# A change to a kernel

A Trainium2 kernel in raw Bass. Each change is traced through the code before it is run; then its result is given, and at the end why.

## The inputs

From the reference program:

~~~python
kernel_name = 'mk_rec_standalone_d1_rec_r8_85f9b7'
~~~

The reference program's inputs, by name, type and shape:

~~~text
r_sequence_ids: int32 [2048, 200]
r_retrieved_indices: int32 [2048, 50]
L0_rec_item_embeddings: float32 [12500, 512]
L0_rec_W_rec: float32 [512, 512]
L0_rec_b_rec: float32 [512]
L0_rec_gate_W: float32 [512, 1024]
L0_rec_gate_b: float32 [512]
L0_rec_proj_W: float32 [12500, 512]
L0_rec_proj_b: float32 [12500]
~~~

## The kernel

This version passes the check below. Parts that the changes do not touch are left out, as marked.

~~~python
from collections import deque
from contextlib import ExitStack
import concourse.bass as bass
from concourse import mybir
F32 = mybir.dt.float32
F16 = mybir.dt.float16
I32 = mybir.dt.int32
U8 = mybir.dt.uint8
ALU = mybir.AluOpType
ACT = mybir.ActivationFunctionType
AX = mybir.AxisListType
P = 128
G = 512
KH = 4
H = 512
QUAD = 4
UNIT = 8
RING = 6
# ... lines 19 to 22 left out
LANES = 2
LANE = 4
# ... lines 25 to 28 left out
ROW_SLOTS = 3
BANKS = 5
COUNT_BANKS = 3
# ... lines 32 to 42 stand in the diff
        self.seq_len, self.top_k = seq_len, top_k
        self.users, self.items, self.hidden = users, items, hidden
        self.low_seq = seq_len - P
        self.chunks = -(-items // P)
        self.pairs = self.chunks // 2
        self.groups = users // G
        self.blocks = users // P
        self.quads = G // QUAD
        self.units = G // UNIT
        self.width = next(n for n in range(512, 0, -1) if items % n == 0)
        self.strips = items // self.width
# ... lines 54 to 56 left out
        assert self.groups == 4 and self.rounds * SLOT == top_k
        assert self.items + self.copies - 1 <= self.chunks * P
        self.place_batches()
    def quads_by(self, i, half=1):
# ... lines 61 to 63 left out
    def place_batches(self):
# ... lines 65 to 74 left out
        done = 0
# ... lines 76 to 97 left out
def pooling_program(nc, pl, ids, ret_ids, emb, w_rec_t, b_rec, w_gate_t, b_gate, proj_t, proj_b,
                    emb_parts, pool_dram, ret_dram, out):
    NQ, NP, NG, NB, K = pl.chunks, pl.pairs, pl.groups, pl.blocks, pl.top_k
    NS, W = pl.strips, pl.width
    GROUP_BLOCKS = G // P
# ... lines 103 to 106 left out
        return sum(1 for turn, j in STEPS if turn <= t)
    def group_of_step(t, j):
        return j // GROUP_BLOCKS if t < NS else t // NS + 1
    with ExitStack() as scope:
        def sem(name):
            return scope.enter_context(nc.semaphore(name))
        def sb(name, shape, dt):
            return scope.enter_context(nc.sbuf_tensor(name, shape, dt))
        counts = sb("counts", [P, 2 * NQ * G], U8)
        ring = sb("ring", [P, RING * 2 * 2 * H], F16)
        mid = sb("mid", [P, STAGE * 4096 + CVT * 2048], U8)
        keys = sb("keys", [P, 12288 + 2 * 8 * NQ * 2 * 2], U8)
        row_hots_t = sb("row_hots", [P, 2 * 8 * P * 2], F16)
# ... lines 120 to 124 left out
        ones_f = sb("ones_f", [P, P], F32)
        identity = sb("identity", [P, P], F32)
        b_rec_t = sb("b_rec_t", [P, KH], F32)
        b_gate_t = sb("b_gate_t", [P, KH], F32)
        norm = sb("norm", [P, NORM], F32)
        small = sb("small", [P, 4], F32)
        expo = sb("expo", [P, 1], I32)
# ... lines 132 to 134 left out
        strip_sq = sb("strip_sq", [P, NS], F32)
        strip_scale = sb("strip_scale", [P, NS], F32)
        strip_unscale = sb("strip_unscale", [P, NS], F32)
        out_scale = sb("out_scale", [P, 2, 2], F32)
        def part_of(tile, at, bytes_, dt):
            return tile[:, at:at + bytes_].bitcast(dt)
        counts_v = counts[:].rearrange("p (t c u) -> p t c u", t=2, c=NQ)
        ring_v = ring[:].rearrange("p (s c t h) -> p s c t h", s=RING, c=2, t=2)
        stage = part_of(mid, 0, STAGE * 4096, F32).rearrange("p (s c h) -> p s c h", s=STAGE, c=2)
        cvt = part_of(mid, STAGE * 4096, CVT * 2048, F16).rearrange("p (s c u) -> p s c u", s=CVT, c=2)
        pool_out = part_of(mid, 0, 8192, F32).rearrange("p (m u) -> p m u", m=KH)
        raw = part_of(keys, 0, 4096, I32)
        chunk_of = part_of(keys, 4096, 4096, F32)
        clamped = part_of(keys, 4096, 4096, I32)
        row_key = part_of(keys, 8192, 2048, F16)
# ... lines 150 to 155 stand in the diff
        scratch_at = side + 3 * NORM_CHUNKS * H * 4
        wrapped = part_of(counts, scratch_at, NB * K * 4, F32)
        chunk_i = part_of(counts, scratch_at + NB * K * 4, NB * K * 4, I32)
# ... lines 159 to 170 stand in the diff
        parts_at = side + 2 * SW * 4
        strip_parts = part_of(counts, parts_at, 2 * 2 * SW * 2, F16).rearrange("p (s t k w) -> p s t k w", s=2, t=2, k=KH)
        square_junk = part_of(counts, parts_at, 2 * SW * 4, F32).rearrange("p (s k w) -> p s k w", s=2, k=KH)
        bias_at = parts_at + 2 * 2 * SW * 2
        bias = part_of(counts, bias_at, 2 * W * 4, F32).rearrange("p (s w) -> p s w", s=2)
        strip_pairs = -(-(2 * SW * 4) // (2 * G))
        bias_pairs = -(-(bias_at + 2 * W * 4 - side) // (2 * G))
# ... lines 178 to 180 left out
        slots.append(part_of(mid, 8192, 4096, F32).rearrange("p (a h) -> p a h", a=SLOT))
        slots += [part_of(counts, slots_at + 4096 * a, 4096, F32).rearrange("p (a h) -> p a h", a=SLOT) for a in range(3)]
        assert slots_at + 3 * 4096 <= 2 * NQ * G
        rows = ring[:, 0:ROW_SLOTS * ROWS * W * 2].bitcast(F32).rearrange("p (s v w) -> p s v w", s=ROW_SLOTS, v=ROWS)
        fused = [part_of(area, 0, 2 * KH * 2 * G * 2, F16).rearrange("p (t k u) -> p t k u", t=2, k=KH)
                 for area in (keys, mid)]
        pooled_ps = scope.enter_context(nc.psum_tensor("pooled_ps", [P, KH, 512], F32))
        count_ps = scope.enter_context(nc.psum_tensor("count_ps", [P, COUNT_BANKS, 512], F32))
        spare_ps = scope.enter_context(nc.psum_tensor("spare_ps", [P, 512], F32))
        dense_ps = [count_ps[:, 0], count_ps[:, 1]]
# ... lines 191 to 223 left out
        biases_in = sem("biases_in")
        rec_in = sem("rec_in")
        gate_in = sem("gate_in")
        pool_in = sem("pool_in")
# ... lines 228 to 233 stand in the diff
        fused_summed = sem("fused_summed")
        fused_scaled = sem("fused_scaled")
        fused_high = sem("fused_high")
        fused_low = sem("fused_low")
# ... lines 238 to 241 left out
        strip_scaled = sem("strip_scaled")
# ... lines 243 to 247 left out
        def wait_pair(eng, p):
            g, i = divmod(p, NP)
            if i == NP - 1:
                eng.wait_ge(pooled_done, KH * (g + 1))
# ... lines 252 to 274 left out
        def _(sp):
            def load_ids(g):
                if g > 0:
                    sp.wait_ge(ids_ready, g)
                sp.dma_start(raw, ids[:, g]).then_inc(ids_in, 16)
            def load_stage(i):
                sp.dma_start(stage[:, i % STAGE], table[:, 2 * i:2 * i + 2]).then_inc(stage_in[i % STAGE], 16)
            def store_parts(i):
                sp.wait_ge(low_made, i + 1)
                sp.dma_start(parts[:, 2 * i:2 * i + 2], ring_v[:, i % RING]).then_inc(ring_stored[i % RING], 16)
            def load_parts(p):
                i = p % NP
                wait_pair(sp, p - RING)
                if p - RING < NP:
                    sp.wait_ge(ring_stored[p % RING], 16 * ((p - RING) // RING + 1))
                sp.wait_ge(ring_stored[i % RING], 16 * (i // RING + 1))
                sp.dma_start(ring_v[:, p % RING], parts[:, 2 * i:2 * i + 2]).then_inc(ring_in[p % RING], 16)
            def store_pool(g):
                sp.wait_ge(pooled_moved, KH * (g + 1))
                sp.dma_start(pool_dram[g], pool_out).then_inc(pool_stored, 16)
# ... lines 295 to 301 stand in the diff
                if t >= 2:
                    sp.wait_ge(strip_low, t - 1)
                sp.dma_start(strip[:, t % 2], proj[:, :, c * W:(c + 1) * W]).then_inc(strip_in[t % 2], 16)
            def load_bias(t):
                c = t % NS
                if t >= 2:
                    sp.wait_ge(logits_moved, ended(t - 2))
                sp.dma_start(bias[:, t % 2], proj_b.rearrange("(a n) -> a n", a=1)[:, c * W:(c + 1) * W]
                             .broadcast_to((P, W))).then_inc(bias_in[t % 2], 16)
            load_ids(0)
            sp.dma_start(ret_rows[:], ret_ids).then_inc(ret_ids_in, 16)
            sp.dma_start(b_rec_t[:], b_rec).then_inc(biases_in, 16)
            sp.dma_start(b_gate_t[:], b_gate).then_inc(biases_in, 16)
            for n in range(NORM):
                if n >= 3:
                    sp.wait_ge(norm_squared, n - 2)
# ... lines 318 to 329 left out
            for g in range(1, NG):
                for i in range(NP):
                    load_parts(g * NP + i)
                    if i == 12:
                        store_pool(g - 1)
# ... lines 335 to 347 stand in the diff
                            load_strip(0)
                            load_strip(1)
            sp.wait_ge(cvt_made, (NG - 1) * NP + bias_pairs)
            load_bias(0)
            load_pool(2)
            store_pool(NG - 1)
# ... lines 354 to 360 stand in the diff
        @block0.gpsimd
        def _(pool):
            source = emb.rearrange("p (c h) -> (p c) h", h=H)
            def column(block, n):
                return bass.IndirectOffsetOnAxis(ret_rows[:, block * K + n:block * K + n + 1], 0)
            def gather_batch(block, r):
                group = pl.group_of[block, r]
                event = pl.freed_by[block, r]
                if event is not None:
                    kind = event[0]
                    if kind == "low":
                        pool.wait_ge(low_made, NP)
                    elif kind == "cvt":
                        pool.wait_ge(cvt_made, NG * NP)
# ... lines 375 to 388 left out
            def gather_lane(block, turn):
                lane = block if block < LANES else 0
                for n in range(turn * LANE, min(turn * LANE + LANE, K)):
                    a = n % LANE
                    to, landed = gathered[:, lane * LANE + a], sum_in[lane][a]
                    if turn == 0:
                        pool.indirect_dma_start(to, None, source, column(block, n)).then_inc(landed, 16)
                    else:
                        pool.wait_ge(landed, lane_landed(block, a) - 16 * len(range(a, K, LANE)) + 16 * turn)
                        pool.indirect_dma_start(to, None, source, column(block, n), compute_op=ALU.add).then_inc(landed, 16)
# ... lines 399 to 415 left out
            def load_ret(g):
                assert stored >= 4 * g + 4
                for block in range(4 * g, 4 * g + 4):
                    wait_ret_stored(pool, block)
# ... lines 420 to 426 stand in the diff
                if index == 3:
                    store_lane(0)
# ... lines 429 to 459 left out
        def _(dve):
# ... lines 461 to 489 left out
            def split_low(i):
                dve.wait_ge(high_made, i + 1)
                dve.scalar_tensor_tensor(ring_v[:, i % RING, :, 1, :], stage[:, i % STAGE], small[:, 1:2],
                                         ring_v[:, i % RING, :, 0, :], ALU.mult, ALU.subtract).then_inc(low_made, 1)
# ... lines 494 to 502 left out
            def move_pooled(g):
                if g > 0:
                    dve.wait_ge(pool_stored, 16 * g)
                for m in range(KH):
                    dve.wait_ge(pooled_done, KH * g + m + 1)
                    dve.tensor_tensor(pool_out[:, m], pooled_ps[:, m], recip[:], ALU.mult).then_inc(pooled_moved, 1)
            def finish_lane(block):
                at = (block if block < LANES else 0) * LANE
                for a in range(LANE):
                    dve.wait_ge(sum_in[at // LANE][a], lane_landed(block, a))
                dve.tensor_tensor(gathered[:, at:at + 2], gathered[:, at:at + 2], gathered[:, at + 2:at + 4], ALU.add)
                dve.drain()
                dve.tensor_tensor(gathered[:, at], gathered[:, at], gathered[:, at + 1], ALU.add).then_inc(lane_made, 1)
# ... lines 516 to 527 left out
            def mix(g):
                dve.wait_ge(dense_moved, 12 * (g + 1))
# ... lines 530 to 533 left out
                dve.drain().then_inc(gate_used, 1)
                dve.tensor_tensor(user_t, user_t, ret_t, ALU.add).then_inc(fused_made, 1)
            def scale_fused(g):
# ... lines 537 to 540 left out
                dve.drain().then_inc(fused_scaled, 1)
            def fused_part(g, part):
                return fused[g // 2][:, part, :, (g % 2) * G:(g % 2 + 1) * G]
            def low_fused(g):
                dve.wait_ge(fused_high, g + 1)
                dve.scalar_tensor_tensor(fused_part(g, 1), user_t, fused_scale[:, g:g + 1], fused_part(g, 0),
                                         ALU.mult, ALU.subtract).then_inc(fused_low, 1)
            def scale_strip(c):
                dve.wait_ge(strip_summed, c + 1)
                dve.drain()
                scale_from_squares(dve, spare_ps[:, c % 2:c % 2 + 1], expo[:], strip_scale[:, c:c + 1],
                                   strip_unscale[:, c:c + 1])
                dve.drain().then_inc(strip_scaled, 1)
            def low_strip(t):
                c = t % NS
                dve.wait_ge(strip_high, t + 1)
                dve.scalar_tensor_tensor(strip_parts[:, t % 2, 1], strip[:, t % 2], strip_scale[:, c:c + 1],
                                         strip_parts[:, t % 2, 0], ALU.mult, ALU.subtract).then_inc(strip_low, 1)
            def scale_out(t):
                c = t % NS
                first, last = (0, 2) if t < NS else (t // NS + 1, t // NS + 2)
# ... lines 562 to 574 stand in the diff
            dve.tensor_scalar(last_row_i, last_row_i, pl.copies - 1, None, ALU.bitwise_and)
            dve.drain()
            dve.tensor_scalar(last_row, last_row_i, float(pl.items - 1), None, ALU.add)
# ... lines 578 to 580 left out
            def make_ret_rows(first, last):
                at = slice(first * K, last * K)
                dve.tensor_scalar(wrapped[:, at], ret_rows[:, at], 0.0, float(pl.items), ALU.is_lt, ALU.mult)
                dve.drain()
                dve.tensor_tensor(wrapped[:, at], wrapped[:, at], ret_rows[:, at], ALU.add)
                dve.drain()
                dve.tensor_scalar(ret_rows[:, at], wrapped[:, at], 0.0, last_row, ALU.max, ALU.min)
# ... lines 588 to 611 left out
            for g in range(NG):
# ... lines 613 to 616 left out
                for i in range(NP):
# ... lines 618 to 623 left out
                    if g + 1 < NG:
# ... lines 625 to 627 left out
                    if g == 0 and i + 3 < NP:
                        split_low(i + 3)
                    before = adds_by_pass(g, i - 1) if i > 0 else adds_by_pass(g - 1, NP - 1)
# ... lines 631 to 638 stand in the diff
                if g + 2 < NG:
                    prepare_ids(g + 2)
                    make_hots((g + 2) * pl.units)
                    make_hots((g + 2) * pl.units + 1)
            move_pooled(NG - 1)
# ... lines 644 to 646 left out
            for n, (t, j) in enumerate(STEPS):
# ... lines 648 to 653 left out
                dve.scalar_tensor_tensor(rows[:, r % ROW_SLOTS, v], logit_ps[n % BANKS][:, 0:W],
                                         out_scale[:, t % 2, j // GROUP_BLOCKS:j // GROUP_BLOCKS + 1], bias[:, t % 2],
                                         ALU.mult, ALU.add).then_inc(logits_moved, 1)
                if j == 1 and t + 1 < NS:
                    scale_strip(t + 1)
                if j == (3 if t < NS else 1) and t + 1 < TURNS:
                    low_strip(t + 1)
                    if (t + 1) % NS > 0:
                        scale_out(t + 1)
# ... lines 663 to 669 stand in the diff
                    dve.drain()
        @block0.scalar
        def _(act):
            def move_quad(q):
                g, k = divmod(q, pl.quads)
                act.wait_ge(quad_counted, q + 1)
                act.activation(counts_v[:, g % 2, :, k * QUAD:(k + 1) * QUAD],
                               count_ps[:, q % COUNT_BANKS, 0:QUAD * NQ].rearrange("p (u c) -> p c u", u=QUAD),
                               ACT.Copy).then_inc(quad_moved, 1)
            def square_norm(n):
                act.wait_ge(norm_in[n % 3], 16 * (n // 3 + 1))
                act.activation(norm_stage[:, n % 3], norm_stage[:, n % 3], ACT.Square, accum_out=norm[:, n:n + 1])\
                    .then_inc(norm_squared, 1)
            def split_high(i):
# ... lines 684 to 687 left out
                act.activation(ring_v[:, i % RING, :, 0, :], stage[:, i % STAGE], ACT.Copy, scale=small[:, 1:2])\
                    .then_inc(high_made, 1)
            def widen(p):
                g, i = divmod(p, NP)
                if i == 0:
                    act.wait_ge(quad_moved, (g + 1) * pl.quads)
# ... lines 694 to 716 stand in the diff
            def high_fused(g):
                act.wait_ge(fused_scaled, g + 1)
                if g == 0:
                    act.wait_ge(quad_counted, NG * pl.quads)
                    act.wait_ge(present_counted, NG)
                if g == 2:
                    act.wait_ge(pool_stored, 16 * NG)
# ... lines 724 to 737 stand in the diff
                if c >= 2:
                    act.wait_ge(logits_made, ended(c - 2))
                act.activation(square_junk[:, c % 2], strip[:, c % 2], ACT.Square, accum_out=strip_sq[:, c:c + 1])\
                    .then_inc(strip_squared, 1)
            def high_strip(t):
                c = t % NS
                act.wait_ge(strip_in[t % 2], 16 * (t // 2 + 1))
                act.wait_ge(strip_scaled, c + 1)
                if t >= 2:
                    act.wait_ge(logits_made, ended(t - 2))
                act.activation(strip_parts[:, t % 2, 0], strip[:, t % 2], ACT.Copy, scale=strip_scale[:, c:c + 1])\
                    .then_inc(strip_high, 1)
            def store_rows(r):
                t, j = STEPS[r * ROWS]
                c = t % NS
                first = group_of_step(t, j) * GROUP_BLOCKS
# ... lines 754 to 771 left out
            for g in range(NG):
                moved = 0
                for i in range(NP):
# ... lines 775 to 777 left out
                    if g + 1 < NG:
# ... lines 779 to 781 left out
                        if g == 0 and i + 3 < NP:
                            split_high(i + 3)
                        if i == NP - 1:
# ... lines 785 to 791 stand in the diff
                            act.wait_ge(cvt_made, NP * (NG - 1) + i)
                            high_strip(0)
# ... lines 794 to 800 stand in the diff
                    store_rows(n // ROWS - 1)
            store_rows(LAST // ROWS - 1)
# ... lines 803 to 805 left out
        def _(pe):
            def count_present(g):
# ... lines 808 to 810 left out
                asked = present[:].rearrange("p (k t v) -> p k t v", t=2, v=2)
                for part in range(2):
                    last = pe.matmul(spare_ps[:].rearrange("p (k v) -> p k v", v=2), ones_h[:], asked[:, :, part, :],
                                     start=(part == 0), stop=(part == 1))
                last.then_inc(present_counted, 1)
            def count_quad(q):
# ... lines 817 to 820 left out
                for u in range(QUAD):
                    pair, v = divmod(q % 2 * QUAD + u, 2)
                    to = count_ps[:, q % COUNT_BANKS, u * NQ:(u + 1) * NQ]
                    for part in range(2):
                        last = pe.matmul(to, row_hots[:, slot, pair * 2 + part, :, v],
                                         chunk_hots[:, slot, pair * 2 + part, :, v],
                                         start=(part == 0), stop=(part == 1))
                last.then_inc(quad_counted, 1)
            def pool_half(g, i, half):
# ... lines 830 to 836 left out
                for m in range(half * KH // 2, (half + 1) * KH // 2):
                    if i == 0 and g > 0:
                        pe.wait_ge(pooled_moved, KH * (g - 1) + m + 1)
                    for c in range(2):
                        for part in range(2):
                            last = pe.matmul(pooled_ps[:, m], ring_v[:, p % RING, c, part, m * P:(m + 1) * P],
                                             cvt[:, p % CVT, c], start=(i == 0 and c == 0 and part == 0),
                                             stop=(i == NP - 1 and c == 1 and part == 1))
                    if i == NP - 1:
# ... lines 846 to 895 stand in the diff
            def make_logits(n):
                t, j = STEPS[n]
# ... lines 898 to 900 left out
                if j % GROUP_BLOCKS == 0:
                    pe.wait_ge(fused_low, g + 1)
                if n == 0:
                    pe.wait_ge(pooled_moved, KH * NG)
# ... lines 905 to 907 left out
                for k in range(KH):
                    for at, (f, w) in enumerate(((0, 0), (0, 1), (1, 0))):
                        last = pe.matmul(logit_ps[n % BANKS][:, 0:W], fused[g // 2][:, f, k, at_user:at_user + P],
                                         strip_parts[:, t % 2, w, k, :],
                                         start=(k == 0 and at == 0), stop=(k == KH - 1 and at == 2))
                last.then_inc(logits_made, 1)
            pe.wait_ge(consts_made, 1)
            count_present(0)
            for q in range(pl.quads):
                count_quad(q)
                if q == 108:
                    pe.wait_ge(norm_squared, NORM)
                    pe.matmul(pooled_ps[:, 0, 0:NORM], ones_f[:], norm[:], start=True, stop=True)\
                        .then_inc(norm_summed, 1)
            for g in range(NG):
                counted = 0
                for i in range(NP):
                    if g == 0 and i == 0:
                        pe.wait_ge(scale_made, 1)
                    if g + 1 < NG and i == 10:
                        count_present(g + 1)
                    for half in range(2):
                        while g + 1 < NG and counted < pl.quads_by(i, half):
                            count_quad((g + 1) * pl.quads + counted)
# ... lines 932 to 945 stand in the diff
    dve.tensor_scalar(expo, expo, float(EXP_BIAS + 2), None, ALU.add)
    dve.drain()
    dve.tensor_scalar(expo, expo, 1, None, ALU.logical_shift_right)
    dve.drain()
    dve.tensor_scalar(expo, expo, -1.0, float(2 * EXP_BIAS + F16_TOP + 1), ALU.mult, ALU.add)
    dve.drain()
    dve.tensor_scalar(expo, expo, float(2 * EXP_BIAS - 1), None, ALU.min)
    dve.drain()
    dve.tensor_scalar(scale.bitcast(I32), expo, 23, None, ALU.logical_shift_left)
    dve.drain()
    dve.tensor_scalar(expo, expo, -1.0, float(2 * EXP_BIAS), ALU.mult, ALU.add)
    dve.drain()
    dve.tensor_scalar(unscale.bitcast(I32), expo, 23, None, ALU.logical_shift_left)
def kernel(r_sequence_ids, r_retrieved_indices, L0_rec_item_embeddings, L0_rec_W_rec, L0_rec_b_rec,
# ... lines 960 to 965 left out
    items, hidden = table.shape
# ... lines 967 to 993 left out
~~~

## The check

Each version is built for the chip and then run in the instruction-level simulator with its race detector on. The run must end, and the outputs must be finite and agree with the reference within bounds. A version can fail by a data race, a semaphore race, a deadlock, NaN or inf, wrong values, a read of memory that it has not written, or a refusal by the build. The simulator fills memory that was never written with NaN and refuses most reads of bytes that still belong to an earlier tile.

## Change 1, to the kernel above

~~~diff
--- before.py
+++ after.py
@@ -32,11 +32,23 @@
 ABSENT = 512.0
 F16_TOP = 14
 EXP_BIAS = 127
-PIECES_PASS = {0: (7, 8, 9, 10, 11, 12, 13, 14, 15, 16, 17, 18), 1: (28, 29, 30, 31, 33, 34, 35, 36, 37, 38, 39, 40)}
-PIECES_LOGITS = {2: (100, 102, 104, 106, 112, 113, 114, 115, 117, 119, 121, 123),
-                 3: (160, 162, 164, 166, 256, 257, 258, 259, 261, 263, 265, 267)}
-MIX_PASS, SUM_PASS, LOW_PASS = {0: 20, 1: 42}, {0: 23, 1: 45}, {0: 24, 1: 46}
-MIX_LOGITS, SUM_LOGITS, LOW_LOGITS = {2: 125, 3: 270}, {2: 130, 3: 275}, {2: 132, 3: 277}
+USER, TURN, GATE = range(3)
+FIRST_TURN = [(kind, m) for kind in (TURN, USER, GATE) for m in range(KH)]
+FIRST_USER = [(kind, m) for kind in (USER, TURN, GATE) for m in range(KH)]
+ORDER = {0: FIRST_TURN, 1: FIRST_TURN, 2: FIRST_USER, 3: FIRST_USER}
+PASS = {
+    0: dict(pool=10, pieces=(8, 9, 10, 11, 12, 13, 14, 15, 21, 22, 23, 24), square=16, sum=17, high=18, low=19,
+            mix=26, fsum=28, flow=29),
+    1: dict(pool=32, pieces=(33, 33, 34, 34, 35, 35, 36, 36, 42, 43, 44, 45), square=37, sum=38, high=39, low=40,
+            mix=46, fsum=48, flow=48),
+}
+LOGITS = {
+    2: dict(pool=96, pieces=(100, 102, 104, 106, 112, 113, 114, 115, 124, 126, 128, 130), square=117, sum=119, high=120,
+            low=122, mix=132, fsum=137, flow=139),
+    3: dict(pool=150, pieces=(152, 154, 156, 158, 256, 257, 258, 259, 268, 270, 272, 274), square=261, sum=263, high=264,
+            low=266, mix=276, fsum=281, flow=283),
+}
+WEIGHTS = dict(square=(3, 4), sum=5, high=(6, 7), low=(6, 7))
 ADDS_PASS = (0, 26, 52, 126)
 class Plan:
     def __init__(self, seq_len, top_k, users, items, hidden):
@@ -150,6 +162,7 @@
         chunk_key = part_of(keys, 10240, 2048, F16)
         chunk_hots = part_of(keys, 12288, 2 * 8 * NQ * 4, F16).rearrange("p (s k c v) -> p s k c v", s=2, k=8, v=2)
         row_hots = row_hots_t[:].rearrange("p (s k c v) -> p s k c v", s=2, k=8, v=2)
+        ret_high_t = sb("ret_high_part", [P, KH * G], F16)
         present = sb("present", [P, 2 * G], F16)
         side = 2 * NQ * G // 2
         norm_stage = part_of(counts, side, 3 * NORM_CHUNKS * H * 4, F32).rearrange("p (s n) -> p s n", s=3)
@@ -159,12 +172,27 @@
         columns_i = part_of(counts, scratch_at + 2 * NB * K * 4, P * 4, I32)
         last_row_i = part_of(counts, scratch_at + 2 * NB * K * 4 + P * 4, 4, I32)
         last_row = part_of(counts, scratch_at + 2 * NB * K * 4 + P * 4 + 4, 4, F32)
-        w_rec = part_of(counts, 0, 8192, F32).rearrange("p (k n) -> p k n", k=KH)
-        w_gate = part_of(counts, 8192, 16384, F32).rearrange("p (k n) -> p k n", k=2 * KH)
-        pool_t = part_of(counts, 24576, 8192, F32).rearrange("p (k u) -> p k u", k=KH)
-        gate_t = pool_t
+        w_rec = part_of(counts, 0, 8192, F16).rearrange("p (t k n) -> p t k n", t=2, k=KH)
+        w_gate = part_of(counts, 8192, 16384, F16).rearrange("p (t k n) -> p t k n", t=2, k=2 * KH)
+        pool_t = part_of(counts, 32768, 8192, F32).rearrange("p (k u) -> p k u", k=KH)
+        gate_t = row_hots_t[:].bitcast(F32).rearrange("p (k u) -> p k u", k=KH)
         user_t = part_of(counts, 32768, 8192, F32).rearrange("p (k u) -> p k u", k=KH)
         ret_t = part_of(counts, 40960, 8192, F32).rearrange("p (k u) -> p k u", k=KH)
+        user_parts = part_of(counts, 24576, 8192, F16).rearrange("p (t k u) -> p t k u", t=2, k=KH)
+        pool_parts = user_parts
+        user_junk = part_of(counts, 24576, 8192, F32).rearrange("p (k u) -> p k u", k=KH)
+        ret_high = ret_high_t[:].rearrange("p (k u) -> p k u", k=KH)
+        ret_low = [present[:].rearrange("p (k u) -> p k u", k=KH // 2),
+                   part_of(keys, 16384, 2048, F16).rearrange("p (k u) -> p k u", k=KH // 2)]
+        ret_junk = gate_t
+        few = part_of(keys, 16384 + 2048, 128, F32)
+        weight_sq, weight_scale, weight_unscale = few[:, 0:2], few[:, 2:4], few[:, 4:6]
+        user_unscale = few[:, 6:7]
+        both_sq, both_scale, gate_unscale = few[:, 8:16], few[:, 16:20], few[:, 20:24]
+        raw_rec = part_of(counts, 24576, 8192, F32).rearrange("p (k n) -> p k n", k=KH)
+        raw_gate = part_of(counts, 32768, 16384, F32).rearrange("p (k n) -> p k n", k=2 * KH)
+        w_rec_junk = part_of(counts, 0, 8192, F32).rearrange("p (k n) -> p k n", k=KH)
+        w_gate_junk = part_of(counts, 8192, 16384, F32).rearrange("p (k n) -> p k n", k=2 * KH)
         ret_raw = row_hots_t[:].bitcast(F32).rearrange("p (b h) -> p b h", b=4)
         SW = KH * W
         strip = part_of(counts, side, 2 * SW * 4, F32).rearrange("p (s k w) -> p s k w", s=2, k=KH)
@@ -228,6 +256,18 @@
         raw_in = sem("raw_in")
         dense_made = sem("dense_made")
         dense_moved = sem("dense_moved")
+        weight_squared = sem("weight_squared")
+        weight_summed = sem("weight_summed")
+        weight_scaled = sem("weight_scaled")
+        weight_high = sem("weight_high")
+        weight_low = sem("weight_low")
+        pool_high = sem("pool_high")
+        pool_low = sem("pool_low")
+        both_squared = sem("both_squared")
+        both_summed = sem("both_summed")
+        both_scaled = sem("both_scaled")
+        both_high = sem("both_high")
+        both_low = sem("both_low")
         gate_used = sem("gate_used")
         fused_made = sem("fused_made")
         fused_squared = sem("fused_squared")
@@ -295,7 +335,9 @@
             def load_pool(g):
                 sp.wait_ge(pool_stored, 16 * (g + 1))
                 if g > 0:
-                    sp.wait_ge(gate_used, g)
+                    sp.wait_ge(fused_low, g)
+                else:
+                    sp.wait_ge(weight_low, 2)
                 sp.dma_start(pool_t, pool_dram[g]).then_inc(pool_in, 16)
             def load_strip(t):
                 c = t % NS
@@ -335,13 +377,13 @@
                     if i == 20 and g == 1:
                         load_ids(3)
                     if g == NG - 1:
-                        if i == 5:
+                        if i == 4:
                             sp.wait_ge(cvt_made, (NG - 1) * NP)
-                            sp.dma_start(w_rec, w_rec_t.rearrange("(k p) n -> p k n", p=P)).then_inc(rec_in, 16)
+                            sp.dma_start(raw_rec, w_rec_t.rearrange("(k p) n -> p k n", p=P)).then_inc(rec_in, 16)
+                            sp.dma_start(raw_gate, w_gate_t.rearrange("(k p) n -> p k n", p=P)).then_inc(gate_in, 16)
+                        if i == 14:
                             load_pool(0)
-                        if i == 8:
-                            sp.dma_start(w_gate, w_gate_t.rearrange("(k p) n -> p k n", p=P)).then_inc(gate_in, 16)
-                        if i == 29:
+                        if i == 35:
                             load_pool(1)
                         if i == 34:
                             sp.wait_ge(cvt_made, (NG - 1) * NP + strip_pairs)
@@ -354,7 +396,7 @@
             for t in range(TURNS):
                 if t + 2 < TURNS:
                     load_strip(t + 2)
-                if t == 17:
+                if t == 18:
                     load_pool(3)
                 if t + 1 < TURNS:
                     load_bias(t + 1)
@@ -420,7 +462,7 @@
                 if g == 0:
                     pool.wait_ge(quad_counted, NG * pl.quads)
                 else:
-                    pool.wait_ge(dense_made, 12 * (g - 1) + 8)
+                    pool.wait_ge(gate_used, g)
                 pool.dma_start(ret_raw, ret_dram[:, 4 * g:4 * g + 4]).then_inc(raw_in, 16)
             stored = SUMMED
             for index, (block, r) in enumerate(pl.batches):
@@ -562,13 +604,60 @@
                 dve.drain()
                 dve.tensor_scalar(out_scale[:, t % 2, 0:last - first], fused_unscale[:, first:last],
                                   strip_unscale[:, c:c + 1], None, ALU.mult)
-            def dense_step(at, mix_at, sum_at, low_at):
-                for g in range(NG):
-                    if mix_at.get(g) == at:
+            def scale_weights():
+                dve.wait_ge(weight_summed, 1)
+                for w in range(2):
+                    dve.drain()
+                    scale_from_squares(dve, spare_ps[:, 8 + w:9 + w], expo[:], weight_scale[:, w:w + 1],
+                                       weight_unscale[:, w:w + 1])
+                dve.drain()
+                dve.tensor_scalar(user_unscale, weight_unscale[:, 0:1], small[:, 2:3], None, ALU.mult)
+                dve.drain().then_inc(weight_scaled, 1)
+            def low_weight(w):
+                raw_w, parts_w = ((raw_rec, w_rec), (raw_gate, w_gate))[w]
+                dve.wait_ge(weight_high, w + 1)
+                dve.scalar_tensor_tensor(parts_w[:, 1], raw_w, weight_scale[:, w:w + 1], parts_w[:, 0],
+                                         ALU.mult, ALU.subtract).then_inc(weight_low, 1)
+            def low_pool(g):
+                dve.wait_ge(pool_high, g + 1)
+                dve.scalar_tensor_tensor(pool_parts[:, 1], pool_t, small[:, 1:2], pool_parts[:, 0],
+                                         ALU.mult, ALU.subtract).then_inc(pool_low, 1)
+            def scale_both(g):
+                dve.wait_ge(both_summed, g + 1)
+                dve.drain()
+                scale_from_squares(dve, spare_ps[:, 10 + g:11 + g], expo[:], both_scale[:, g:g + 1],
+                                   gate_unscale[:, g:g + 1])
+                dve.drain()
+                dve.tensor_scalar(gate_unscale[:, g:g + 1], gate_unscale[:, g:g + 1], weight_unscale[:, 1:2], None, ALU.mult)
+                dve.drain().then_inc(both_scaled, 1)
+            def low_both(g):
+                dve.wait_ge(both_high, 2 * g + 1)
+                dve.scalar_tensor_tensor(user_parts[:, 1], user_t, both_scale[:, g:g + 1], user_parts[:, 0],
+                                         ALU.mult, ALU.subtract).then_inc(both_low, 1)
+                dve.wait_ge(both_high, 2 * g + 2)
+                for half in range(2):
+                    at = slice(half * KH // 2, (half + 1) * KH // 2)
+                    dve.scalar_tensor_tensor(ret_low[half], ret_t[:, at], both_scale[:, g:g + 1], ret_high[:, at],
+                                             ALU.mult, ALU.subtract).then_inc(both_low, 1)
+            def dense_step(at, places):
+                if places is PASS:
+                    if WEIGHTS["sum"] == at:
+                        scale_weights()
+                    for w in range(2):
+                        if WEIGHTS["low"][w] == at:
+                            low_weight(w)
+                for g, place in places.items():
+                    if place["pool"] == at:
+                        low_pool(g)
+                    if place["sum"] == at:
+                        scale_both(g)
+                    if place["low"] == at:
+                        low_both(g)
+                    if place["mix"] == at:
                         mix(g)
-                    if sum_at.get(g) == at:
+                    if place["fsum"] == at:
                         scale_fused(g)
-                    if low_at.get(g) == at:
+                    if place["flow"] == at:
                         low_fused(g)
             dve.wait_ge(columns_made, 1)
             dve.tensor_copy(pair_columns[:], columns_i.rearrange("p (c a) -> p c a", a=1).broadcast_to((P, P, 2)))
@@ -631,8 +720,8 @@
                     for k in range(before, adds_by_pass(g, i)):
                         add_batch(k)
                     if g == NG - 1:
-                        dense_step(i, MIX_PASS, SUM_PASS, LOW_PASS)
-                        if i == 38:
+                        dense_step(i, PASS)
+                        if i == 36:
                             scale_strip(0)
                         if i == 42:
                             low_strip(0)
@@ -663,7 +752,7 @@
                         dve.drain()
                 for k in range(adds_by_block(n - 1), adds_by_block(n)):
                     add_batch(k)
-                dense_step(n, MIX_LOGITS, SUM_LOGITS, LOW_LOGITS)
+                dense_step(n, LOGITS)
                 if t + 1 in (NS, 2 * NS) and n + 1 == ended(t):
                     dve.drain()
                     scale_out(t + 1)
@@ -694,23 +783,49 @@
                 if p >= CVT:
                     wait_pair(act, p - CVT)
                 act.activation(cvt[:, p % CVT], counts_v[:, g % 2, 2 * i:2 * i + 2], ACT.Copy).then_inc(cvt_made, 1)
-            def move_dense(g, piece):
-                z = 12 * g + piece
+            def square_weight(w):
+                act.wait_ge((rec_in, gate_in)[w], 16)
+                act.activation((w_rec_junk, w_gate_junk)[w], (raw_rec, raw_gate)[w], ACT.Square,
+                               accum_out=weight_sq[:, w:w + 1]).then_inc(weight_squared, 1)
+            def high_weight(w):
+                act.wait_ge(weight_scaled, 1)
+                act.activation((w_rec, w_gate)[w][:, 0], (raw_rec, raw_gate)[w], ACT.Copy,
+                               scale=weight_scale[:, w:w + 1]).then_inc(weight_high, 1)
+            def high_pool(g):
+                act.wait_ge(pool_in, 16 * (g + 1))
+                if g == 0:
+                    act.wait_ge(weight_low, 2)
+                act.activation(pool_parts[:, 0], pool_t, ACT.Copy, scale=small[:, 1:2]).then_inc(pool_high, 1)
+            def move_dense(g, s):
+                z = 12 * g + s
+                kind, m = ORDER[g][s]
+                source = dense_ps[s % 2]
                 act.wait_ge(dense_made, z + 1)
-                m = piece % KH
-                source = dense_ps[piece % 2]
-                if piece < 4:
+                if kind == USER:
                     if g > 0:
                         act.wait_ge(fused_low, g)
-                    if z == 0:
+                    else:
                         act.wait_ge(biases_in, 32)
-                    act.activation(user_t[:, m], source, ACT.Identity, bias=b_rec_t[:, m:m + 1]).then_inc(dense_moved, 1)
-                elif piece < 8:
+                    act.activation(user_t[:, m], source, ACT.Identity, scale=user_unscale,
+                                   bias=b_rec_t[:, m:m + 1]).then_inc(dense_moved, 1)
+                elif kind == TURN:
                     if g > 0:
                         act.wait_ge(fused_made, g)
+                    else:
+                        act.wait_ge(weight_low, 2)
                     act.activation(ret_t[:, m], source, ACT.Copy, scale=1.0 / K).then_inc(dense_moved, 1)
                 else:
-                    act.activation(gate_t[:, m], source, ACT.Sigmoid, bias=b_gate_t[:, m:m + 1]).then_inc(dense_moved, 1)
+                    act.activation(gate_t[:, m], source, ACT.Sigmoid, scale=gate_unscale[:, g:g + 1],
+                                   bias=b_gate_t[:, m:m + 1]).then_inc(dense_moved, 1)
+            def square_both(g):
+                act.wait_ge(dense_moved, 12 * g + 8)
+                act.activation(user_junk, user_t, ACT.Square, accum_out=both_sq[:, 2 * g:2 * g + 1])
+                act.activation(ret_junk, ret_t, ACT.Square, accum_out=both_sq[:, 2 * g + 1:2 * g + 2])\
+                    .then_inc(both_squared, 1)
+            def high_both(g):
+                act.wait_ge(both_scaled, g + 1)
+                act.activation(user_parts[:, 0], user_t, ACT.Copy, scale=both_scale[:, g:g + 1]).then_inc(both_high, 1)
+                act.activation(ret_high, ret_t, ACT.Copy, scale=both_scale[:, g:g + 1]).then_inc(both_high, 1)
             def square_fused(g):
                 act.wait_ge(fused_made, g + 1)
                 act.activation(ret_t, user_t, ACT.Square, accum_out=fused_sq[:, g:g + 1]).then_inc(fused_squared, 1)
@@ -724,14 +839,26 @@
                     act.wait_ge(added, pl.mid_until)
                 act.activation(fused[g // 2][:, 0, :, (g % 2) * G:(g % 2 + 1) * G], user_t, ACT.Copy,
                                scale=fused_scale[:, g:g + 1]).then_inc(fused_high, 1)
-            def dense_step(at, pieces, mix_at, sum_at):
-                for g in range(NG):
+            def dense_step(at, places):
+                if places is PASS:
+                    for w in range(2):
+                        if WEIGHTS["square"][w] == at:
+                            square_weight(w)
+                        if WEIGHTS["high"][w] == at:
+                            high_weight(w)
+                for g, place in places.items():
+                    if place["pool"] == at:
+                        high_pool(g)
                     for piece in range(12):
-                        if g in pieces and pieces[g][piece] == at:
+                        if place["pieces"][piece] == at:
                             move_dense(g, piece)
-                    if mix_at.get(g) == at:
+                    if place["square"] == at:
+                        square_both(g)
+                    if place["high"] == at:
+                        high_both(g)
+                    if place["mix"] == at:
                         square_fused(g)
-                    if sum_at.get(g) == at:
+                    if place["fsum"] == at:
                         high_fused(g)
             def square_strip(c):
                 act.wait_ge(strip_in[c % 2], 16 * (c // 2 + 1))
@@ -785,7 +912,7 @@
                             widen(p + 1)
                             widen(p + 2)
                     else:
-                        dense_step(i, PIECES_PASS, MIX_PASS, SUM_PASS)
+                        dense_step(i, PASS)
                         if i == 34:
                             square_strip(0)
                         if i == 38:
@@ -794,7 +921,7 @@
             for n, (t, j) in enumerate(STEPS):
                 if j == 0 and t + 1 < NS:
                     square_strip(t + 1)
-                dense_step(n, PIECES_LOGITS, MIX_LOGITS, SUM_LOGITS)
+                dense_step(n, LOGITS)
                 if j == (2 if t < NS else 0) and t + 1 < TURNS:
                     high_strip(t + 1)
                 if n >= ROWS + 2 and n % ROWS == 2:
@@ -846,50 +973,74 @@
                         last.then_inc(pooled_done, 1)
                 if i < NP - 1 and half == 1:
                     last.then_inc(pair_pooled, 1)
-            def dense_piece(g, piece):
-                z = 12 * g + piece
-                m = piece % KH
-                to = dense_ps[piece % 2]
+            def split_products(to, weights, high, low, m, first, last):
+                for k in range(KH):
+                    for at, (w, x) in enumerate(((0, high[k]), (0, low[k]), (1, high[k]))):
+                        done = pe.matmul(to, weights[:, w, k, m * P:(m + 1) * P], x,
+                                         start=(first and k == 0 and at == 0), stop=(last and k == KH - 1 and at == 2))
+                return done
+            def dense_piece(g, s):
+                z = 12 * g + s
+                kind, m = ORDER[g][s]
+                to = dense_ps[s % 2]
                 if z >= 2:
                     pe.wait_ge(dense_moved, z - 1)
-                if piece < 4:
-                    pe.wait_ge(rec_in, 16)
-                    pe.wait_ge(pool_in, 16 * (g + 1))
-                    for k in range(KH):
-                        last = pe.matmul(to, w_rec[:, k, m * P:(m + 1) * P], pool_t[:, k],
-                                         start=(k == 0), stop=(k == KH - 1))
-                elif piece < 8:
+                if kind == USER:
+                    pe.wait_ge(weight_low, 2)
+                    pe.wait_ge(pool_low, g + 1)
+                    high, low = ([pool_parts[:, t, k] for k in range(KH)] for t in range(2))
+                    last = split_products(to, w_rec, high, low, m, True, True)
+                elif kind == TURN:
                     pe.wait_ge(raw_in, 16 * (g + 1))
                     for b in range(4):
                         last = pe.transpose(to[:, b * P:(b + 1) * P], ret_raw[:, b, m * P:(m + 1) * P], identity[:])
                 else:
-                    pe.wait_ge(gate_in, 16)
-                    pe.wait_ge(dense_moved, 12 * g + 8)
-                    for k in range(2 * KH):
-                        last = pe.matmul(to, w_gate[:, k, m * P:(m + 1) * P],
-                                         user_t[:, k] if k < KH else ret_t[:, k - KH],
-                                         start=(k == 0), stop=(k == 2 * KH - 1))
+                    pe.wait_ge(both_low, 3 * g + 3)
+                    high, low = ([user_parts[:, t, k] for k in range(KH)] for t in range(2))
+                    split_products(to, w_gate[:, :, 0:KH], high, low, m, True, False)
+                    high, low = [ret_high[:, k] for k in range(KH)], [ret_low[k // 2][:, k % 2] for k in range(KH)]
+                    last = split_products(to, w_gate[:, :, KH:2 * KH], high, low, m, False, True)
                 last.then_inc(dense_made, 1)
-            def wait_sums_read(strips, groups):
+            sums_made = {"weight": 0, "both": 0, "fused": 0, "strip": 0}
+            def wait_sums_read(kind):
                 pe.wait_ge(recip_made, NG)
-                if strips > 0:
-                    pe.wait_ge(strip_scaled, strips)
-                if groups > 0:
-                    pe.wait_ge(fused_scaled, groups)
+                if sums_made["weight"] > 0:
+                    pe.wait_ge(weight_scaled, sums_made["weight"])
+                if sums_made["both"] > 0:
+                    pe.wait_ge(both_scaled, sums_made["both"])
+                if sums_made["fused"] > 0:
+                    pe.wait_ge(fused_scaled, sums_made["fused"])
+                if sums_made["strip"] > 0:
+                    pe.wait_ge(strip_scaled, sums_made["strip"])
+                sums_made[kind] += 1
+            def sum_weights():
+                wait_sums_read("weight")
+                pe.wait_ge(weight_squared, 2)
+                pe.matmul(spare_ps[:, 8:10], ones_f[:], weight_sq, start=True, stop=True).then_inc(weight_summed, 1)
+            def sum_both(g):
+                wait_sums_read("both")
+                pe.wait_ge(both_squared, g + 1)
+                pe.matmul(spare_ps[:, 10 + g:11 + g], ones_f[:], both_sq[:, 2 * g:2 * g + 1], start=True, stop=False)
+                pe.matmul(spare_ps[:, 10 + g:11 + g], ones_f[:], both_sq[:, 2 * g + 1:2 * g + 2], start=False, stop=True)\
+                    .then_inc(both_summed, 1)
             def sum_fused(g):
-                wait_sums_read((0, 1, 18, 25)[g], g)
+                wait_sums_read("fused")
                 pe.wait_ge(fused_squared, g + 1)
                 pe.matmul(spare_ps[:, 4 + g:5 + g], ones_f[:], fused_sq[:, g:g + 1], start=True, stop=True)\
                     .then_inc(fused_summed, 1)
-            def dense_step(at, pieces, sum_at):
-                for g in range(NG):
+            def dense_step(at, places):
+                if places is PASS and WEIGHTS["sum"] == at:
+                    sum_weights()
+                for g, place in places.items():
                     for piece in range(12):
-                        if g in pieces and pieces[g][piece] == at:
+                        if place["pieces"][piece] == at:
                             dense_piece(g, piece)
-                    if sum_at.get(g) == at:
+                    if place["sum"] == at:
+                        sum_both(g)
+                    if place["fsum"] == at:
                         sum_fused(g)
             def sum_strip(c):
-                wait_sums_read(c, 1 if c == 0 else 2 if c < 18 else 3)
+                wait_sums_read("strip")
                 pe.wait_ge(strip_squared, c + 1)
                 pe.matmul(spare_ps[:, c % 2:c % 2 + 1], ones_f[:], strip_sq[:, c:c + 1], start=True, stop=True)\
                     .then_inc(strip_summed, 1)
@@ -932,14 +1083,14 @@
                             counted += 1
                         pool_half(g, i, half)
                     if g == NG - 1:
-                        dense_step(i, PIECES_PASS, SUM_PASS)
+                        dense_step(i, PASS)
                         if i == 36:
                             sum_strip(0)
             for n, (t, j) in enumerate(STEPS):
                 make_logits(n)
                 if j == 1 and t + 1 < NS:
                     sum_strip(t + 1)
-                dense_step(n, PIECES_LOGITS, SUM_LOGITS)
+                dense_step(n, LOGITS)
 def scale_from_squares(dve, squares, expo, scale, unscale):
     dve.tensor_scalar(expo, squares.bitcast(I32), 23, None, ALU.logical_shift_right)
     dve.drain()
~~~

### Trace

1. Hunks in order.
- Schedules become `PASS`, `LOGITS`, `WEIGHTS`; `ORDER` puts TURN first for groups 0 and 1.
- Adds tile `ret_high_part`.
- Weights become fp16 pairs. `pool_t` moves onto `user_t`, `gate_t` onto `row_hots_t`. New views sit in `counts`, `keys` and `present`.
- Twelve semaphores are added.
- SP: `load_pool` waits change; raw weights load at i 4, pools at 14 and 35, pool 3 at t 18.
- Pool: `load_ret` waits `gate_used`.
- DVE: scale and low steps; `scale_strip(0)` moves to 36.
- ACT: squares, highs, scaled moves.
- PE: `split_products`, `sum_weights`, `sum_both`, counted sum waits on `spare_ps`.

2. Do the views fit? `flow=48` needs at least 49 pairs; `keys` holds 12288+64·NQ bytes. For NQ=98 that is 18560. `fused[0]` takes 0..16384, `ret_low[1]` 16384..18432, `few` 18432..18560, exactly the end. `few` has 32 floats; the highest column used is 23. `side` is 98·512=50176, and `ret_t` ends at 49152. fp16 weights: 2·4·512·2=8192 and 2·8·512·2=16384 bytes, as sliced. `present` is 2048 bytes, matching 2·512·2. The SBUF total cannot be formed; growth is 4096 bytes.

3. Are the borrowed bytes free? `raw_rec` and `raw_gate` (24576..49152) lie in the even half of `counts`; SP waits `cvt_made` 3·NP, so group 2 is widened. `weight_sq` sits over `chunk_hots`. ACT writes it at step 3, after its own widen of pair 3·NP waited `quad_moved` 4·quads, hence all counts. `ret_low[0]` over `present` is written by DVE at step 19, behind `both_summed`, and PE had waited `recip_made` NG there. These are ordered.

4. Weight chain. ACT squares at 3 and 4; PE sums at 5 after `weight_squared` 2; DVE scales at 5 with drains; ACT highs at 6, 7 wait `weight_scaled`; DVE lows wait `weight_high` w+1. Can ACT block at step 3 on `rec_in` forever? SP at i 4 needs only pair 3·NP-2 pooled and `cvt_made` 3·NP, both from pass 2. No cycle.

5. `pool_t` equals `user_t`: does a USER move overwrite pool data still being split? PE waits `pool_low` g+1 before the first USER product, and ACT waits `dense_made` z+1. Group 0's load waits `weight_low` 2, so `raw_gate` is finished. Later loads wait `fused_low` g, the last reader of `user_t`. `pool_parts` over `raw_rec` is covered by `high_pool`'s `weight_low` 2. `ret_t` over `raw_gate` is covered by the `else` of TURN. That suspicion has no remaining path.

6. `user_junk` over `pool_parts`: `square_both` waits `dense_moved` 12g+8. For g=0 this is eight pieces, TURN and USER, at 8..15, so PE has finished reading. The second `square_both` activation alone increments; the first has none. Does PE read `both_sq[:, 2g]` too early? ScalarE's queue is strict FIFO in the Trainium skill's PSUM page, and an increment attached to an engine instruction fires on completion. That page does not spell out completion order between two activations, so a small doubt remains. `high_both` then writes behind `both_scaled`.

7. Beside `row_hots`, `row_hots_t` has three uses: `ret_raw`, `ret_junk`, `gate_t`. The junk write follows all TURN moves. Gate moves follow on ACT. The next `load_ret(g)` waits `gate_used` g, from the drain in `mix`. PE transposes wait `raw_in`. The order is complete.

8. Can the later `gate_used` wait deadlock Pool? `load_ret(1)` now needs DVE step 26, formerly PE step 14. If batches behind it had to be added by step 26, it would cycle. The call sites and `adds_by_pass` are left out. The TURN pieces of group 1 stay at 33, and those of 2 and 3 at 112 and 256, which suggests that the ret sums finish after 26, 46 and 132. No printed line shows a cycle. Group 0's TURN pieces move from 11 to 8; the line behind that is also unseen.

9. SP and `pool_in`. Group 0: ACT waits at 10; SP at i 14 needs pair 8 pooled and `weight_low` 2 (step 7). Group 1: ACT waits at 32; SP at i 35 needs pair 29 pooled and `fused_low` 1 (DVE 29). Parts to 35 are already loaded. Group 2: `fused_low` 2 comes at i 48, and the ACT need is n 96. Group 3: with NS=25, as the removed tuple suggests, step 150 is t 18, j 6. SP's t=18 turn first waits `strip_low` 19 (n=139), then `fused_low` 3 (n=139), and `load_bias(19)` is needed from 152. It advances.

10. Dense banks: `s % 2` equals z%2 since 12 is even; PE waits `dense_moved` z-1 before reusing a bank. Piece 0 has no such wait, but PE's `pool_half` needs pair 3·NP widened, which needed every quad moved out of `count_ps`. Doubled entries 33,33 run in order on PE and ACT.

11. `spare_ps`: columns 8..9 weights, 10..13 both, 4..7 fused, 0..1 strips. A `start=True` clears the bank's bits, as the PSUM page says, but not data; the two `sum_both` matmuls are adjacent, so the second adds. Before each sum PE waits every earlier kind scaled. First trips: `both` 0 waits `weight_scaled` 1. Middle: `sum_both(1)` at 38 waits `strip_scaled` 1, which DVE makes at 36, now moved from 38. At n=137 (j 1) PE sums strip 18, then fused 2 waits 19 strips; DVE runs `scale_strip` before `dense_step`. Last: fused 3 at 281 waits `both_scaled` 4, made at 263. No bank conflict and no hang.

12. GATE operands: PE waits `both_low` 3g+3; `low_both` makes three increments after `both_high` 2g+1 and 2g+2. Rewrites for g+1 follow `dense_moved` 12(g+1) on DVE and ACT's own gate moves. Both groups of products share one accumulation: start at the first, stop at the last.

13. Values: `user_unscale` is `weight_unscale`·`small[:, 2:3]`, and pool is scaled by `small[:, 1:2]`. The write of column 2 is left out; the inverse scale there fits the four-column tile. A mean of embeddings stays within the table's fp16 range. `gate_unscale` multiplies both unscales. Three-product splits keep near-fp32 precision. Per-partition fp32 scales and fp16 operands are legal, and all inputs start at partition 0.

14. Weighing: no printed fault is found. The riskiest new access is loading `pool_t` onto `user_t`, closed by `sp.wait_ge(fused_low, g)`; the riskiest unseen matter is where `load_ret` stands. The forecast is a pass, with deadlock as the chief alternative.

Verdict before the run: it passes the check (chance of passing: 76 in 100).

### Result

The version passed the check. It also gave the right result on a Trainium2 chip.

## Why change 1 passed

A near version failed with a data race:

~~~text
RaceCondition: Single-core race (core 0)
READ(counts) without proper synchronization with prior op WRITE(counts) which is Activation instruction #752, but this READ is only synchronized with Activation instructions through #750.
Prior Instruction I-9595 : ACT Activation wait:S[biases_in]>=32 out=[dt.float32@counts_set+9216:[[25088, 128], [1, 512]]] in=[dt.float32@count_ps_set:[[1536, 128], [1, 512]], dt.float32@b_rec_t_set+2:[[4, 128], [1, 1]], dt.float32@keys_set+4614:[[4640, 128], [1, 1]], 0] func=ActivationFunctionType.Identity  update:S[dense_moved]++1
[cut]
~~~

From that version to this one:

~~~diff
--- before.py
+++ after.py
@@ -722,5 +722,5 @@
                     if g == NG - 1:
                         dense_step(i, PASS)
-                        if i == 38:
+                        if i == 36:
                             scale_strip(0)
                         if i == 42:
@@ -819,4 +819,5 @@
                                    bias=b_gate_t[:, m:m + 1]).then_inc(dense_moved, 1)
             def square_both(g):
+                act.wait_ge(dense_moved, 12 * g + 8)
                 act.activation(user_junk, user_t, ACT.Square, accum_out=both_sq[:, 2 * g:2 * g + 1])
                 act.activation(ret_junk, ret_t, ACT.Square, accum_out=both_sq[:, 2 * g + 1:2 * g + 2])\
~~~

The easiest break is on ScalarE alone. Each USER piece writes `user_t[:, m]` with `.then_inc(dense_moved, 1)`, and `square_both` then reads the whole of `user_t` on the same engine. `act.wait_ge(dense_moved, 12 * g + 8)` keeps it right: eight TURN and USER pieces of group g must have completed, not merely been issued.

The near version lacks that wait. Its message names an Identity write at float32 offset 9216 of `counts`, byte 36864, which is `user_t[:, 2]`; `biases_in` >= 32 makes it group 0. The read is not named; likely it is the `user_junk` square. PE's `dense_moved` >= 6 before piece 7, reached through `dense_made`, likely explains ordering only through #750. That issue order does not suffice comes from the message. The Trainium skill's VectorE page likewise reports a ScalarE accumulator output read stale by the next op without a semaphore.

The other hunk guards a second place. PE's `sum_both(1)` at 38 waits `strip_scaled` >= 1. With `scale_strip(0)` at 38, DVE runs it after `dense_step(38)`, whose `scale_both(1)` waits for that very sum: by the code a cycle, not run to that point. At 36 the scale comes first.

The trace in hindsight. The forecast was right. Step 6 decided it, but only partly for the true reason: it used `dense_moved` 12g+8 to show that "PE has finished reading", and did not say that the same wait orders ScalarE's own writes of `user_t` before its reads. Step 11 did catch the move of `scale_strip(0)` to 36. Step 2's assumed NQ=98 is confirmed by the message: 25088·4 = 100352 = 2·98·512, and 4640·4 = 18560. Steps 8, 9 and 13 rested on left-out lines: Pool's batch order, the definition of `STEPS`, and `small[:, 2:3]`. The pass settles that Pool's `gate_used` wait makes no deadlock, and the simulator accepts the two squares with one increment. The correct chip result supports the values for that run.

To carry over. When a change adds a ScalarE instruction that reads what ScalarE itself just wrote, look for a wait on the writers' completion count, and when a PE sum waits on every earlier scale, check that DVE issues that scale before it waits for the sum.
